# A change to a kernel

A Trainium2 kernel in Tile for eight cores. Each change is traced through the code before it is run; then its result is given, and at the end why.

## The inputs

From the reference program:

~~~python
kernel_name = 'mk_adaln_attn_ffn_d1_seqx_r4_553b1d'
~~~

The reference program's inputs, by name, type and shape, before any split over the cores:

~~~text
x: bfloat16 [8, 512, 256]
cond_1024: bfloat16 [8, 256]
L0_cond_Wx: bfloat16 [256, 256]
L0_cond_Wh: bfloat16 [256, 256]
L0_cond_b: bfloat16 [256]
L0_attn_A_log: bfloat16 [64]
L0_attn_D: bfloat16 [256]
L0_attn_C_re: bfloat16 [256, 64]
L0_attn_C_im: bfloat16 [256, 64]
L0_attn_log_dt: bfloat16 [256]
L0_cond2_W_f: bfloat16 [256, 256]
L0_cond2_b_f: bfloat16 [256]
L0_cond2_W_i: bfloat16 [256, 256]
L0_cond2_b_i: bfloat16 [256]
L0_cond2_W_h: bfloat16 [256, 256]
L0_cond2_b_h: bfloat16 [256]
L0_ffn_router_w: bfloat16 [256, 16]
L0_ffn_router_b: bfloat16 [16]
L0_ffn_w_gate: bfloat16 [16, 256, 352]
L0_ffn_w_up: bfloat16 [16, 256, 352]
L0_ffn_w_down: bfloat16 [16, 352, 256]
L0_ffn_sw_gate: bfloat16 [256, 352]
L0_ffn_sw_up: bfloat16 [256, 352]
L0_ffn_sw_down: bfloat16 [352, 256]
~~~

## The kernel

This version passes the check below.

~~~python
import ml_dtypes
import numpy as np
import concourse.bass as bass
import concourse.tile as tile
from concourse import mybir
from concourse.kernels.custom_comms.mesh import tile_mesh_allgather_device
from concourse.replica_groups import get_cc_xor_peer_info
F32, F16, BF = mybir.dt.float32, mybir.dt.float16, mybir.dt.bfloat16
U32, U16, I32 = mybir.dt.uint32, mybir.dt.uint16, mybir.dt.int32
AF = mybir.ActivationFunctionType
OP = mybir.AluOpType
AX = mybir.AxisListType
SYNC = mybir.DependencyInfo(mybir.DependencyClass.Sync, mybir.DependencyReason.DATA)
NOSYNC = mybir.DependencyInfo(mybir.DependencyClass.NoSync, mybir.DependencyReason.SCHED_ONLY)
GROUPS = [list(range(8))]
ALL = ("core_a", "core_b", "hbm")
WARM = 18
NSEG = 64
E = 16
NT = 23
CAP = 640.0
TOL = 2.0 ** -8
NFIX = 16
LATE = 3
OOB = 2000.0
def input_shard_spec():
    return {
        "x": (ALL, None, None),
        "cond_1024": (ALL, None),
        "L0_attn_C_re": (ALL, None),
        "L0_attn_log_dt": (ALL,),
    }
def _tables():
    p = np.arange(128)
    base = 8 * (p % 64) + p // 64
    kk = np.arange(512)
    fwd = np.zeros((128, 4, 1024), np.float16)
    for g in range(4):
        t = base + 2 * g
        ang = np.pi * ((t[:, None] * (2 * kk[None, :] + 1)) % 2048) / 1024.0
        fwd[:, g, :512] = np.cos(ang)
        fwd[:, g, 512:] = np.sin(ang)
    l = np.arange(512)
    inv = np.zeros((128, 8, 512), np.float16)
    for q in range(4):
        k = 128 * q + p
        ang = np.pi * ((l[None, :] * (2 * k[:, None] + 1)) % 2048) / 1024.0
        inv[:, q, :] = np.cos(ang)
        inv[:, 4 + q, :] = np.sin(ang)
    return fwd, inv, base.astype(np.float32)
def kernel(tc, ins, outs):
    nc = tc.nc
    V, S, P, G, D = nc.vector, nc.scalar, nc.tensor, nc.gpsimd, nc.sync
    fwd_np, inv_np, base_np = _tables()
    fwd_d = nc.inline_tensor(fwd_np, name="dft_fwd")
    inv_d = nc.inline_tensor(inv_np, name="dft_inv")
    eyeb_d = nc.inline_tensor(np.eye(128).astype(ml_dtypes.bfloat16), name="eye_b")
    c_tri, c_base, c_row, c_iota, c_thr, c_tau, c_dst, c_g2, c_p = 0, 128, 256, 384, 400, 404, 428, 432, 440
    cst_np = np.zeros((128, 441), np.float32)
    cst_np[:, c_tri:c_tri + 128] = np.triu(np.ones((128, 128)), 1)
    cst_np[:, c_base:c_base + 128] = base_np
    cst_np[:, c_row:c_row + 128] = np.arange(128)
    cst_np[:, c_iota:c_iota + E] = np.arange(E)
    cst_np[:, c_thr:c_thr + 4] = 128 * np.arange(4)
    cst_np[:, c_tau:c_tau + NT] = np.arange(NT)
    cst_np[:, c_dst:c_dst + 4] = 8 * np.arange(128)[:, None] + 2 * np.arange(4)[None, :] + 1 - OOB
    cst_np[:, c_g2:c_g2 + 8] = (np.arange(2)[:, None] + 2 * np.arange(4)[None, :]).reshape(8)
    cst_np[:, c_p] = np.arange(128)
    cst_d = nc.inline_tensor(cst_np, name="consts")
    lower = (np.arange(8)[None, :] < np.arange(8)[:, None]).astype(np.float32)
    mask_d = nc.inline_tensor(np.tile(lower, (1, 128)), name="lowmask")
    xin, out = ins["x"], outs[0]
    pid = nc.sync.partition_id()
    with tc.sbuf_pool(name="sb", bufs=1) as sb, tc.sbuf_pool(name="wk", bufs=2) as wk, \
            tc.psum_pool(name="ps", bufs=1) as ps:
        turns = []
        def pt(tag, shape=(128, 512), dt=F32, name=None):
            if tag == "u":
                tag = "bk"[len(turns) % 2]
                turns.append(tag)
            return ps.tile(list(shape), dt, tag=tag, bufs=2, name=name or "ps_" + tag)
        x_t = sb.tile([128, 4, 256], BF, name="x_t")
        D.dma_start(out=x_t[:], in_=xin[0].rearrange("(i p) d -> p i d", p=128))
        eyeb = sb.tile([128, 128], BF, name="eyeb")
        S.dma_start(out=eyeb[:], in_=eyeb_d[:, :])
        Wx = sb.tile([128, 2, 256], BF, name="Wx")
        D.dma_start(out=Wx[:], in_=ins["L0_cond_Wx"].rearrange("(k p) h -> p k h", p=128))
        Wh = sb.tile([128, 2, 256], BF, name="Wh")
        S.dma_start(out=Wh[:], in_=ins["L0_cond_Wh"].rearrange("(k p) h -> p k h", p=128))
        brow = sb.tile([128, 256], BF, name="brow")
        G.memset(brow[:], 0.0)
        row0 = sb.tile([2, 128], BF, name="row0")
        D.dma_start(out=row0[:], in_=ins["cond_1024"][0].rearrange("(k p) -> k p", p=128))
        G.dma_start(out=brow[0:1, :], in_=ins["L0_cond_b"].rearrange("(o d) -> o d", o=1))
        dtb = sb.tile([128, 16], BF, name="dtb")
        alb = sb.tile([128, 1], BF, name="alb")
        for h in range(2):
            D.dma_start(out=alb[64 * h:64 * h + 64, :], in_=ins["L0_attn_A_log"].rearrange("(n o) -> n o", o=1))
            D.dma_start(out=dtb[64 * h:64 * h + 64, :],
                        in_=ins["L0_attn_log_dt"][16 * h:16 * h + 16].rearrange("(o m) -> o m", o=1).to_broadcast([64, 16]))
        rows = sb.tile([8, 128], BF, name="rows")
        for i, n in enumerate(["L0_attn_D", "L0_cond2_b_f", "L0_cond2_b_i", "L0_cond2_b_h"]):
            G.dma_start(out=rows[2 * i:2 * i + 2, :], in_=ins[n].rearrange("(k p) -> k p", p=128))
        cst = sb.tile([128, 441], F32, name="cst")
        D.dma_start(out=cst[:], in_=cst_d[:, :])
        C16 = sb.tile([16, 2, 64], BF, name="C16")
        G.dma_start(out=C16[:], in_=ins["L0_attn_C_re"].rearrange("(h m) n -> m h n", h=2))
        fwd = sb.tile([128, 4, 1024], F16, name="fwd", tag="fwd")
        D.dma_start(out=fwd[:], in_=fwd_d[:, :, :])
        gw_n = {}
        for n in ("W_f", "W_i", "W_h"):
            gw_n[n] = sb.tile([128, 2, 256], BF, name="n" + n)
            D.dma_start(out=gw_n[n][:], in_=ins["L0_cond2_" + n].rearrange("(k p) d -> p k d", p=128))
        inv = sb.tile([128, 8, 512], F16, name="inv", tag="inv")
        D.dma_start(out=inv[:], in_=inv_d[:, :, :])
        lmask = sb.tile([128, 8], F32, name="lmask")
        D.dma_start(out=lmask[:], in_=mask_d[bass.ds(pid, 1), :].rearrange("o (p r) -> (o p) r", p=128))
        rw = sb.tile([128, 2, E], BF, name="rw")
        D.dma_start(out=rw[:], in_=ins["L0_ffn_router_w"].rearrange("(k p) e -> p k e", p=128))
        rbp = sb.tile([128, E], BF, name="rbp")
        G.memset(rbp[:], 0.0)
        D.dma_start(out=rbp[0:1, :], in_=ins["L0_ffn_router_b"].rearrange("(o e) -> o e", o=1))
        wg = sb.tile([128, E + 1, 2, 352], BF, name="wg")
        wu = sb.tile([128, E + 1, 2, 352], BF, name="wu")
        wd = sb.tile([128, E + 1, 3, 256], BF, name="wd")
        G.memset(wd[96:128, :, 2, :], 0.0)
        for (t, n) in ((wg, "gate"), (wu, "up")):
            D.dma_start(out=t[:, E, :, :], in_=ins["L0_ffn_sw_" + n].rearrange("(k p) f -> p k f", p=128))
        D.dma_start(out=wd[:, E, 0:2, :], in_=ins["L0_ffn_sw_down"][0:256].rearrange("(k p) f -> p k f", p=128))
        D.dma_start(out=wd[0:96, E, 2, :], in_=ins["L0_ffn_sw_down"][256:352])
        for e in range(E):
            D.dma_start(out=wg[:, e, :, :], in_=ins["L0_ffn_w_gate"][e].rearrange("(k p) f -> p k f", p=128))
            D.dma_start(out=wu[:, e, :, :], in_=ins["L0_ffn_w_up"][e].rearrange("(k p) f -> p k f", p=128))
            D.dma_start(out=wd[:, e, 0:2, :], in_=ins["L0_ffn_w_down"][e, 0:256].rearrange("(k p) f -> p k f", p=128))
            if e % 4 == 3:
                D.dma_start(out=wd[0:96, e - 3:e + 1, 2, :], in_=ins["L0_ffn_w_down"][e - 3:e + 1, 256:352].rearrange("e p f -> p e f"))
        ones_s = sb.tile([128, 128], BF, name="ones_s")
        V.memset(ones_s[:], 1.0)
        ones4 = sb.tile([128, 256], BF, name="ones4")
        V.memset(ones4[:], 1.0)
        zero = sb.tile([128, 512], F32, name="zero")
        G.memset(zero[:], 0.0)
        rw32 = sb.tile([128, 2, E], F32, name="rw32")
        G.tensor_copy(out=rw32[:], in_=rw[:])
        epsb = sb.tile([128, 1], F32, name="epsb")
        V.memset(epsb[:], 1e-8)
        xP = sb.tile([128, 2, 8, NSEG + 3], BF, name="xP")
        V.memset(xP[:, :, :, 0:3], 0.0)
        xT = xP[:, :, :, 3:]
        for h in range(2):
            px = pt("a", (128, 512), BF, "px")
            for i in range(4):
                P.transpose(px[:, 128 * i:128 * i + 128], x_t[:, i, 128 * h:128 * h + 128], eyeb[:])
            dst, src = xT[:, h].rearrange("p s k -> p k s"), px[:].rearrange("p (k s) -> p k s", s=8)
            if h:
                S.activation(out=dst, in_=src, func=AF.Copy)
            else:
                V.tensor_copy(out=dst, in_=src)
        h0v = sb.tile([128, 2], F32, name="h0v")
        vec = sb.tile([128, 8], F32, name="vec")
        Dv, bfv, biv, bhv = (vec[:, 2 * i:2 * i + 2] for i in range(4))
        eyeh = sb.tile([128, 128], F16, name="eyeh")
        V.tensor_copy(out=eyeh[:], in_=eyeb[:])
        hA = [sb.tile([128, 2, 2, 32], F16, name=f"hs{i}") for i in range(2)]
        uT = sb.tile([128, 2, 8, NSEG], F16, name="uT")
        latest = {}
        def seq(engine, inst):
            if engine in latest:
                tc.add_manual_dep(inst.ins, latest[engine].ins.name, NOSYNC, reason="in the order written")
            latest[engine] = inst
            return inst
        def mm(*args, **kw):
            return seq("PE", P.matmul(*args, skip_group_check=True, **kw))
        def turn_pe(*args):
            return seq("PE", P.transpose(*args))
        def act(**kw):
            return seq("ACT", S.activation(**kw))
        u4 = sb.tile([128, 4, 256], F16, name="u4")
        todo = []
        def fft_turn(U, g):
            pu = pt("a", (128, 256), F16, "pu")
            for h in range(2):
                turn_pe(pu[:, 128 * h:128 * h + 128],
                        uT[:, h, 2 * g:2 * g + 2, :].rearrange("p s k -> p (s k)"), eyeh[:])
            V.tensor_copy(out=u4[:, g, :], in_=pu[:])
            todo.extend((U, g, q) for q in (0, 4, 1, 5, 2, 6, 3, 7))
        def fft_queue(n):
            for U, g, q in todo[:n]:
                mm(U[q % 4][:, q // 4, :], lhsT=fwd[:, g, 128 * q:128 * q + 128], rhs=u4[:, g, :],
                   start=(g == 0 and q < 4), stop=(g == 3))
            del todo[:n]
        trib = sb.tile([128, 128], BF, name="trib")
        V.tensor_copy(out=trib[:], in_=cst[:, c_tri:c_tri + 128])
        i128 = sb.tile([128, 128], BF, name="i128")
        V.tensor_copy(out=i128[:], in_=cst[:, c_row:c_row + 128])
        alpha = sb.tile([128, 1], F32, name="alpha")
        dts = sb.tile([128, 16], F32, name="dts")
        nad = sb.tile([128, 16], F32, name="nad")
        arg2 = sb.tile([128, 16, 2, 4], F32, name="arg2")
        E2r = sb.tile([128, 16, 2, 4], F32, name="E2r")
        E2 = sb.tile([128, 16, 2, 2, 4], F16, name="E2")
        V.memset(E2[:], 0.0)
        E1 = sb.tile([128, 16, 2, 64], F16, name="E1", tag="e4")
        Kt = sb.tile([128, 4, 32], F16, name="Kt")
        Kmy = sb.tile([128, 256], F16, name="Kmy")
        Kall = sb.tile([128, 8, 256], F16, name="Kall")
        gwT = {}
        diagD = sb.tile([128, 2, 128], BF, name="diagD")
        def k_scales():
            pv = pt("k", (128, 8), BF, "pv")
            turn_pe(pv[:], rows[:], eyeb[0:8, 0:8])
            V.tensor_copy(out=vec[:], in_=pv[:])
            pc = pt("k", (128, 16), BF, "pc")
            turn_pe(pc[:], C16[:].rearrange("m h n -> m (h n)"), eyeb[0:16, 0:16])
            act(out=alpha[:], in_=alb[:], func=AF.Exp)
            act(out=dts[:], in_=dtb[:], func=AF.Exp)
            V.tensor_scalar(out=nad[:], in0=dts[:], scalar1=alpha[:], scalar2=-1.0, op0=OP.mult, op1=OP.mult)
            V.tensor_tensor(out=arg2[:].rearrange("p m s g -> p m (s g)"), in0=nad[:].unsqueeze(2).to_broadcast([128, 16, 8]),
                            in1=cst[:, c_g2:c_g2 + 8].unsqueeze(1).to_broadcast([128, 16, 8]), op=OP.mult)
            return pc
        def k_phases(pc):
            act(out=E2r[:], in_=arg2[:], func=AF.Exp)
            for h in range(2):
                half = slice(64 * h, 64 * h + 64)
                V.tensor_tensor(out=E2[half, :, h].rearrange("p m s g -> p m (s g)"), in0=E2r[half].rearrange("p m s g -> p m (s g)"),
                                in1=pc[half].unsqueeze(2).to_broadcast([64, 16, 8]), op=OP.mult)
        def k_rates(c):
            arg1 = wk.tile([128, 2, 64], F32, name="arg1", bufs=3)
            V.tensor_tensor(out=arg1[:], in0=nad[:, 2 * c:2 * c + 2].unsqueeze(2).to_broadcast([128, 2, 64]),
                            in1=cst[:, c_base:c_base + 64].unsqueeze(1).to_broadcast([128, 2, 64]), op=OP.mult)
            act(out=E1[:, 2 * c:2 * c + 2, 0, :], in_=arg1[:], func=AF.Exp)
            V.tensor_copy(out=E1[:, 2 * c:2 * c + 2, 1, :], in_=E1[:, 2 * c:2 * c + 2, 0, :])
        kps = {}
        def k_times(part):
            if part == 0:
                kps["pk"] = pt("k", (128, 16, 2, 2, 4), F32, "pk")
            pk = kps["pk"]
            for m in range(4 * part, 4 * part + 4):
                mm(pk[:, m].rearrange("p h s g -> p (h s g)"), lhsT=E1[:, m].rearrange("p s k -> p (s k)"),
                   rhs=E2[:, m].rearrange("p h s g -> p (h s g)"), start=(m == 0), stop=(m == 15))
            if part == 3:
                for s2 in range(2):
                    half = slice(64 * s2, 64 * s2 + 64)
                    for h in range(2):
                        V.tensor_copy(out=Kt[half, :, 16 * h:16 * h + 16].rearrange("p g m -> p m g"), in_=pk[half, :, h, s2, :])
        def k_spectrum(part):
            if part == 0:
                kps["pkf"] = pt("k", (128, 8, 32), F32, "pkf")
            pkf = kps["pkf"]
            for q in (part,):
                for g in range(4):
                    mm(pkf[:, q, :], lhsT=fwd[:, g, 128 * q:128 * q + 128], rhs=Kt[:, g, :],
                       start=(q == 0 and g == 0), stop=(g == 3))
            if part == 7:
                V.tensor_scalar(out=Kmy[:], in0=pkf[:].rearrange("p q m -> p (q m)"), scalar1=1.0 / 512.0, scalar2=None, op0=OP.mult)
                tile_mesh_allgather_device(tc, Kall[:], Kmy[:], "R p f -> S p R f", replica_groups=GROUPS)
        def gate_weights(n):
            gwT[n] = sb.tile([128, 2, 256], BF, name="T" + n)
            pw = pt("a", (128, 2, 256), BF, "pw")
            for k in range(2):
                for h in range(2):
                    turn_pe(pw[:, k, 128 * h:128 * h + 128], gw_n[n][:, h, 128 * k:128 * k + 128], eyeb[:])
            V.tensor_copy(out=gwT[n][:], in_=pw[:])
        xw = [pt("t", (128, 8, 2, 32), F32, f"xw{i}") for i in range(2)]
        def x_part(i, part):
            m, k = part // 3, part % 3
            if k < 2:
                mm(xw[i][:, :, m, :], lhsT=Wx[:, k, 128 * m:128 * m + 128], rhs=xT[:, k, :, 32 * i:32 * i + 32],
                   start=(part == 0), stop=False)
            else:
                mm(xw[i][:, :, m, :], lhsT=brow[:, 128 * m:128 * m + 128], rhs=ones4[:].rearrange("p (s k) -> p s k", k=32),
                   start=False, stop=False)
        between = {2 * j: [] for j in range(WARM + 9)}
        between.update({2 * j + 1: [] for j in range(WARM + 9)})
        def at(j, i, f, *args):
            between[2 * j + i].append(lambda: f(*args))
        def scales():
            kps["pc"] = k_scales()
        at(2, 1, scales)
        at(4, 0, lambda: k_phases(kps["pc"]))
        for c in range(8):
            at(4 + (c + 1) // 2, (c + 1) % 2, k_rates, c)
        for c in range(6):
            at(11 + c, 1, x_part, 0, c)
            at(4 + c, 1, x_part, 1, c)
        for c in range(4):
            at(8 + c, 0, k_times, c)
        for c in range(8):
            at(12 + c, 0, k_spectrum, c)
        U = []
        def start_fft():
            U.extend(pt("u", (128, 2, 256), F32, f"U{i}") for i in range(4))
        at(WARM + 2, 1, start_fft)
        at(WARM, 0, gate_weights, "W_f")
        at(WARM, 1, gate_weights, "W_i")
        at(WARM + 1, 0, gate_weights, "W_h")
        for g in range(4):
            at(WARM + 2 * g + 2, 1, fft_turn, U, g)
            if g < 3:
                for b in range(4):
                    at(WARM + 2 * g + 3 + b // 2, b % 2, fft_queue, 2)
        def fill(i, j, m):
            if m == 0:
                pr[i, j // 2] = pt("ab"[i], (128, 2, 2, 32), F32, "pr")
            o = pr[i, j // 2][:, :, m, :]
            c = 3 + (j - WARM) // 8 + 32 * i
            s = (j - WARM) % 8
            for k in range(2):
                mm(o, lhsT=Wx[:, k, 128 * m:128 * m + 128], rhs=xP[:, k, s:s + 2, c:c + 32], start=(m == 0 and k == 0), stop=False)
            mm(o, lhsT=brow[:, 128 * m:128 * m + 128], rhs=ones_s[:, 0:64].rearrange("p (s k) -> p s k", s=2), start=False, stop=False)
        guess = sb.tile([128, 2, NSEG], F16, name="guess")
        prev = None
        pr = {}
        for i in range(2):
            for m in range(2):
                fill(i, 0, m)
        for j in range(WARM + 8):
            a = max(0, -(-(WARM - j) // 8))
            d = j - WARM
            nxt = hA[(j + 1) % 2]
            if j == WARM:
                G.tensor_copy(out=guess[:].rearrange("p m (h k) -> p h m k", h=2), in_=prev[:])
            for i in range(2):
                c0 = a if i == 0 else 0
                pre = pr[i, j // 2][:, j % 2] if j < WARM else xw[i][:, d]
                if prev is not None:
                    for k in range(2):
                        for m in range(2):
                            mm(pre[:, m, c0:], lhsT=Wh[:, k, 128 * m:128 * m + 128], rhs=prev[:, i, k, c0:],
                               start=False, stop=(k == 1))
                act(out=nxt[:, i, :, c0:], in_=pre[:, :, c0:], func=AF.Tanh)
                if j >= WARM:
                    V.tensor_copy(out=uT[:, :, d, 32 * i:32 * i + 32], in_=nxt[:, i])
                if j // 2 * 2 + 2 < WARM:
                    fill(i, j // 2 * 2 + 2, j % 2)
                if i == 1 and j == 0:
                    ph = pt("t", (128, 2), BF, "ph")
                    turn_pe(ph[:], row0[:], eyeb[0:2, 0:2])
                    V.tensor_copy(out=h0v[:], in_=ph[:])
                    for t in hA:
                        V.tensor_copy(out=t[:, 0, :, 0:3], in_=h0v[:].unsqueeze(2).to_broadcast([128, 2, 3]))
                for f in between[2 * j + i]:
                    f()
            prev = nxt
        for f in between[2 * (WARM + 8)] + between[2 * (WARM + 8) + 1]:
            f()
        fft_queue(32)
        for h in range(2):
            V.tensor_scalar(out=diagD[:, h, :], in0=eyeb[:], scalar1=Dv[:, h:h + 1], scalar2=None, op0=OP.mult)
        gap = sb.tile([128, 2, NSEG - 1], F32, name="gap")
        G.tensor_tensor(out=gap[:], in0=guess[:, :, 1:NSEG], in1=uT[:, :, 7, 0:NSEG - 1], op=OP.subtract)
        G.tensor_tensor(out=gap[:], in0=gap[:], in1=gap[:], op=OP.mult)
        worst = sb.tile([128, 1], F32, name="worst")
        V.reduce_max(out=worst[:], in_=gap[:].rearrange("p m k -> p (m k)"), axis=AX.X)
        bad = sb.tile([128, 1], BF, name="bad")
        V.tensor_scalar(out=bad[:], in0=worst[:], scalar1=TOL * TOL, scalar2=None, op0=OP.is_gt)
        pbad = pt("t", (1, 1), F32, "pbad")
        P.matmul(pbad[:], lhsT=bad[:], rhs=ones_s[:, 0:1], start=True, stop=True)
        nbad = sb.tile([1, 1], I32, name="nbad")
        V.tensor_copy(out=nbad[:], in_=pbad[:])
        apart = nc.values_load(nbad[:], min_val=0, max_val=128,
                               skip_runtime_bounds_check_because="a count of at most 128 partitions")
        Us = sb.tile([128, 4, 2, 256], F16, name="Us", tag="e4")
        Y = sb.tile([128, 2, 4, 256], F16, name="Y", tag="Y")
        x1 = sb.tile([128, 2, 512], F16, name="x1")
        dummy = sb.tile([1, 4], F32, name="dummy")
        def conv(U, preload):
            if preload:
                S.activation(out=dummy[:, 0:1], in_=uT[0:1, 0, 7, 63:64], func=AF.Sigmoid)
            x1p = [pt("a", (128, 512), F32, "x1p") for h in range(2)]
            for h in range(2):
                P.matmul(x1p[h][:], lhsT=eyeb[:], rhs=xT[:, h].rearrange("p s k -> p k s"), start=True, stop=False)
                P.matmul(x1p[h][:], lhsT=diagD[:, h, :], rhs=uT[:, h].rearrange("p s k -> p k s"), start=False, stop=False)
            for i in range(4):
                S.activation(out=Us[:, i], in_=U[i][:], func=AF.Copy)
                uu = Us[:, i].rearrange("p c (r m) -> p c r m", m=32)
                kc, ks = (Kall[:, :, 32 * q:32 * q + 32].unsqueeze(1).to_broadcast([128, 2, 8, 32]) for q in (i, 4 + i))
                tA = wk.tile([128, 2, 256], F16, name="tA")
                tB = wk.tile([128, 2, 256], F16, name="tB")
                V.tensor_tensor(out=tA[:].rearrange("p c (r m) -> p c r m", m=32), in0=uu, in1=kc, op=OP.mult)
                (G if i % 2 == 1 else V).tensor_tensor(out=tB[:].rearrange("p c (r m) -> p c r m", m=32), in0=uu, in1=ks, op=OP.mult)
                V.tensor_tensor(out=Y[:, 0, i], in0=tA[:, 0], in1=tB[:, 1], op=OP.subtract)
                V.tensor_tensor(out=Y[:, 1, i], in0=tB[:, 0], in1=tA[:, 1], op=OP.add)
            if preload:
                scrap = pt("t", (128, 512), F32, "scrap")
                for i in range(3):
                    P.matmul(scrap[:], lhsT=eyeh[:], rhs=Us[:, i].rearrange("p c m -> p (c m)"), start=True, stop=True)
            for i in range(4):
                for c in range(2):
                    for h in range(2):
                        P.matmul(x1p[h][:], lhsT=Y[:, c, i, 128 * h:128 * h + 128], rhs=inv[:, 4 * c + i, :],
                                 start=False, stop=(i == 3 and c == 1))
            S.activation(out=x1[:, 0], in_=x1p[0][:], func=AF.Copy)
            V.tensor_copy(out=x1[:, 1], in_=x1p[1][:])
        conv(U, True)
        with tc.If(apart > 0):
            hc = sb.tile([128, 2], F16, name="hc")
            V.tensor_copy(out=hc[:], in_=h0v[:])
            with tc.For_i(0, NSEG) as kk:
                for s in range(8):
                    pr1 = pt("a", (128, 2), F32, "pr1")
                    for m in range(2):
                        cols = slice(128 * m, 128 * m + 128)
                        for k in range(2):
                            P.matmul(pr1[:, m:m + 1], lhsT=Wx[:, k, cols], rhs=xT[:, k, s, bass.ds(kk, 1)],
                                     start=(m == 0 and k == 0), stop=False, skip_group_check=True)
                        P.matmul(pr1[:, m:m + 1], lhsT=brow[:, cols], rhs=ones_s[:, 0:1], start=False, stop=False,
                                 skip_group_check=True)
                        for k in range(2):
                            P.matmul(pr1[:, m:m + 1], lhsT=Wh[:, k, cols], rhs=hc[:, k:k + 1], start=False, stop=(k == 1),
                                     skip_group_check=True)
                    S.activation(out=hc[:], in_=pr1[:], func=AF.Tanh)
                    V.tensor_copy(out=uT[:, :, s, bass.ds(kk, 1)], in_=hc[:].unsqueeze(2))
            U = [pt("u", (128, 2, 256), F32, f"V{i}") for i in range(4)]
            for g in range(4):
                fft_turn(U, g)
            fft_queue(32)
            conv(U, False)
        hT = sb.tile([128, 2, 512], F32, name="hT", tag="Y")
        hi = sb.tile([128, 2, 512], F16, name="hi")
        gt = sb.tile([128, 16, 512], F32, name="gt", tag="big")
        sf, si, gs, tc1, lnf, L, Gs, Q = ([gt[:, 2 * n + m, :] for m in range(2)] for n in range(8))
        Pn, r = si, Gs
        for m in range(2):
            pg = {}
            for n, tg in (("W_f", "u"), ("W_i", "u"), ("W_h", "t")):
                pg[n] = pt(tg, (128, 512), F32, "pg" + n)
                for k in range(2):
                    P.matmul(pg[n][:], lhsT=gwT[n][:, k, 128 * m:128 * m + 128], rhs=x1[:, k, :],
                             start=(k == 0), stop=(k == 1))
            S.activation(out=sf[m], in_=pg["W_f"][:], func=AF.Sigmoid, bias=bfv[:, m:m + 1])
            last_sig = S.activation(out=si[m], in_=pg["W_i"][:], func=AF.Sigmoid, bias=biv[:, m:m + 1])
            V.scalar_tensor_tensor(out=gs[m], in0=sf[m], scalar=epsb[:], in1=si[m], op0=OP.add, op1=OP.add)
            V.scalar_tensor_tensor(out=sf[m], in0=gs[m], scalar=epsb[:], in1=sf[m], op0=OP.mult, op1=OP.add)
            V.scalar_tensor_tensor(out=tc1[m], in0=pg["W_h"][:], scalar=bhv[:, m:m + 1], in1=si[m],
                                   op0=OP.add, op1=OP.mult)
        load_ln = S.preload_act_table_set("natural_log_exp_and_others")
        tc.add_manual_dep(load_ln.ins, last_sig.ins.name, NOSYNC, reason="one table switch")
        for m in range(2):
            ln = S.activation(out=gs[m], in_=gs[m], func=AF.Ln)
            tc.add_manual_dep(ln.ins, load_ln.ins.name, NOSYNC, reason="one table switch")
            ln = S.activation(out=lnf[m], in_=sf[m], func=AF.Ln)
            tc.add_manual_dep(ln.ins, load_ln.ins.name, NOSYNC, reason="one table switch")
            V.tensor_tensor_scan(out=L[m], data0=lnf[m], data1=gs[m], initial=0.0, op0=OP.add, op1=OP.subtract)
        for m in range(2):
            S.activation(out=r[m], in_=gs[m], func=AF.Exp, scale=-1.0)
            G.tensor_tensor(out=tc1[m], in0=tc1[m], in1=r[m], op=OP.mult)
            (G if m else V).tensor_tensor(out=sf[m], in0=sf[m], in1=r[m], op=OP.mult)
        for m in range(2):
            S.activation(out=Pn[m], in_=L[m], func=AF.Exp, scale=-1.0, bias=L[m][:, 511:512])
            S.activation(out=Q[m], in_=L[m], func=AF.Exp)
        for m in range(2):
            V.tensor_tensor_scan(out=Gs[m], data0=tc1[m], data1=sf[m], initial=0.0, op0=OP.add, op1=OP.mult)
            V.tensor_tensor(out=Gs[m], in0=Gs[m], in1=Pn[m], op=OP.mult)
            V.scalar_tensor_tensor(out=hT[:, m], in0=Q[m], scalar=h0v[:, m:m + 1], in1=Gs[m], op0=OP.mult, op1=OP.add)
            S.activation(out=hi[:, m], in_=hT[:, m], func=AF.Copy)
        pl = pt("t", (128, 4, E), F32, "pl")
        for i in range(4):
            P.matmul(pl[:, i, :], lhsT=ones_s[:], rhs=rbp[:], start=(i == 0), stop=False, skip_group_check=True)
        for k in range(2):
            for i in range(4):
                last_pl = P.matmul(pl[:, i, :], lhsT=hT[:, k, 128 * i:128 * i + 128], rhs=rw32[:, k, :],
                         start=False, stop=(k == 1), skip_group_check=True)
        htok = sb.tile([128, 4, 256], F16, name="htok")
        pht = pt("a", (128, 4, 256), F16, "pht")
        for k in range(2):
            for i in range(4):
                x = P.transpose(pht[:, i, 128 * k:128 * k + 128], hi[:, k, 128 * i:128 * i + 128], eyeh[:])
                tc.add_manual_dep(x.ins, last_pl.ins.name, NOSYNC, reason="router first")
        for i2 in range(2):
            S.activation(out=htok[:, 2 * i2:2 * i2 + 2, :], in_=pht[:, 2 * i2:2 * i2 + 2, :], func=AF.Copy)
        m8 = sb.tile([128, 4, 8], F32, name="m8")
        i8 = sb.tile([128, 4, 8], U32, name="i8")
        for i in range(4):
            V.max(out=m8[:, i, :], in_=pl[:, i, :])
        for i in range(4):
            V.max_index(out=i8[:, i, :], in_max=m8[:, i, :], in_values=pl[:, i, :])
        ix = sb.tile([128, 2, 4], F32, name="ix")
        V.tensor_copy(out=ix[:], in_=i8[:, :, 0:2].rearrange("p i k -> p k i"))
        iota = cst[:, c_iota:c_iota + E]
        oh = sb.tile([128, 2, 4, E], F32, name="oh")
        V.tensor_tensor(out=oh[:], in0=iota.unsqueeze(1).unsqueeze(1).to_broadcast([128, 2, 4, E]),
                        in1=ix[:].unsqueeze(3).to_broadcast([128, 2, 4, E]), op=OP.is_equal)
        Mb = sb.tile([128, 4, E], BF, name="Mb")
        V.tensor_tensor(out=Mb[:], in0=oh[:, 0], in1=oh[:, 1], op=OP.add)
        ptot = pt("a", (128, E), F32, "ptot")
        for i in range(4):
            P.matmul(ptot[:], lhsT=ones_s[:], rhs=Mb[:, i, :], start=(i == 0), stop=(i == 3))
        ppos = pt("t", (128, 4, E), F32, "ppos")
        P.matmul(ppos[:], lhsT=trib[:], rhs=Mb[:], start=True, stop=False, skip_group_check=True)
        for i in range(3):
            for i2 in range(i + 1, 4):
                last_pos = P.matmul(ppos[:, i2, :], lhsT=ones_s[:], rhs=Mb[:, i, :], start=False, stop=(i == 2), skip_group_check=True)
        gtm = sb.tile([128, E, 4], F32, name="gtm")
        V.tensor_tensor(out=gtm[:], in0=ptot[:].unsqueeze(2).to_broadcast([128, E, 4]),
                        in1=cst[:, c_thr:c_thr + 4].unsqueeze(1).to_broadcast([128, E, 4]), op=OP.is_gt)
        ntl = sb.tile([128, E], F32, name="ntl")
        V.reduce_sum(out=ntl[:], in_=gtm[:], axis=AX.X)
        tend = sb.tile([128, E], F32, name="tend")
        V.tensor_tensor_scan(out=tend[:], data0=ntl[:], data1=zero[:, 0:E], initial=0.0, op0=OP.add, op1=OP.add)
        gst = sb.tile([128, E], F32, name="gst")
        V.tensor_tensor(out=gst[:], in0=tend[:], in1=ntl[:], op=OP.subtract)
        gsl = sb.tile([128, 4, E], F32, name="gsl")
        V.scalar_tensor_tensor(out=gsl[:], in0=gst[:].unsqueeze(1).to_broadcast([128, 4, E]), scalar=128.0, in1=ppos[:],
                               op0=OP.mult, op1=OP.add)
        etm = sb.tile([128, E], F32, name="etm")
        V.tensor_scalar(out=etm[:], in0=tend[:], scalar1=cst[:, c_p:c_p + 1], scalar2=None, op0=OP.is_le)
        etc = sb.tile([128, 1], F32, name="etc")
        V.reduce_sum(out=etc[:], in_=etm[:], axis=AX.X)
        etb = sb.tile([128, 1], BF, name="etb")
        V.tensor_copy(out=etb[:], in_=etc[:])
        pet = pt("a", (1, 32), F32, "pet")
        P.matmul(pet[:], lhsT=etb[:], rhs=eyeb[:, 0:32], start=True, stop=True)
        slot = sb.tile([128, 2, 4], F32, name="slot")
        tmp = sb.tile([128, 2, 4, E], F32, name="slot_tmp")
        V.tensor_tensor(out=tmp[:], in0=oh[:], in1=gsl[:].unsqueeze(1).to_broadcast([128, 2, 4, E]), op=OP.mult)
        V.reduce_sum(out=slot[:], in_=tmp[:], axis=AX.X)
        eti = sb.tile([1, NT], I32, name="eti")
        V.tensor_copy(out=eti[:], in_=pet[:, 0:NT])
        firsts = {}
        def tile_slots(t0, t1):
            n = t1 - t0
            tau = cst[:, c_tau + t0:c_tau + t1]
            aa = sb.tile([128, 2, n, 4], F32, name=f"aa{t0}")
            for k in range(2):
                V.scalar_tensor_tensor(out=aa[:, k], in0=tau.unsqueeze(2).to_broadcast([128, n, 4]), scalar=-128.0,
                                       in1=slot[:, k].unsqueeze(1).to_broadcast([128, n, 4]), op0=OP.mult, op1=OP.add)
            V.scalar_tensor_tensor(out=aa[:], in0=aa[:], scalar=-128.0, in1=aa[:], op0=OP.mult, op1=OP.max)
            last = V.tensor_tensor(out=stau[:, t0:t1], in0=aa[:, 0], in1=aa[:, 1], op=OP.min)
            in0t = sb.tile([128, n, 4], F32, name=f"in0t{t0}")
            V.tensor_tensor(out=in0t[:], in0=aa[:, 0], in1=aa[:, 1], op=OP.is_lt)
            firsts[t0] = in0t
            V.tensor_tensor(out=rdst[:, t0:t1], in0=cst[:, c_dst:c_dst + 4].unsqueeze(1).to_broadcast([128, n, 4]), in1=in0t[:],
                            op=OP.subtract)
            return last
        stau = sb.tile([128, NT, 4], BF, name="stau")
        rdst = sb.tile([128, NT, 4], F16, name="rdst")
        routed = tile_slots(0, NFIX)
        def load_experts(t0, t1):
            _, regs = nc.values_load_multi_w_load_instructions(
                eti[0:1, t0:t1], engines=[mybir.EngineType.PE], min_val=0, max_val=E,
                skip_runtime_bounds_check_because="a count of at most 16 thresholds")
            return list(regs)
        ev = dict(zip(range(NFIX), load_experts(0, NFIX)))
        ET = mybir.EngineType
        def tile_exists(t):
            return nc.values_load(eti[0:1, t:t + 1], engines=[ET.PE, ET.Activation, ET.DVE, ET.Pool], min_val=0, max_val=E,
                                  skip_runtime_bounds_check_because="a count of at most 16 thresholds") < E
        more = tile_exists(NFIX)
        cnt = sb.tile([128, E], F32, name="cnt")
        x = V.tensor_copy(out=cnt[:], in_=ptot[:])
        tc.add_manual_dep(x.ins, routed.ins.name, NOSYNC, reason="routing first")
        call = sb.tile([128, 8, E], F32, name="call")
        tile_mesh_allgather_device(tc, call[:], cnt[:], "R p f -> S p R f", replica_groups=GROUPS)
        dl = sb.tile([128, 4, E], F32, name="dl")
        x = V.tensor_tensor(out=dl[:], in0=pl[:], in1=m8[:, :, 0:1].to_broadcast([128, 4, E]), op=OP.subtract)
        ex = sb.tile([128, 4, E], F32, name="ex")
        last_exp = S.activation(out=ex[:], in_=dl[:], func=AF.Exp)
        basep = sb.tile([128, 4, 256], F32, name="basep", tag="e4")
        acts = sb.tile([128, 3, 512], BF, name="acts")
        for f in range(3):
            w_f = min(128, 352 - 128 * f)
            pgt = pt("u", (128, 512), F32, "pgt")
            pup = pt("u", (128, 512), F32, "pup")
            for (pp_, w_) in ((pgt, wg), (pup, wu)):
                for k in range(2):
                    x = P.matmul(pp_[0:w_f, :], lhsT=w_[:, E, k, 128 * f:128 * f + w_f], rhs=hi[:, k, :], start=(k == 0), stop=(k == 1))
                    tc.add_manual_dep(x.ins, (last_pl if f < 1 else last_pos).ins.name, NOSYNC, reason="routing first")
            sg = wk.tile([128, 512], BF, name="sg", bufs=2)
            sl = S.activation(out=sg[0:w_f, :], in_=pgt[0:w_f, :], func=AF.Silu)
            tc.add_manual_dep(sl.ins, last_exp.ins.name, NOSYNC, reason="one table switch")
            su = wk.tile([128, 512], BF, name="su", bufs=2)
            S.activation(out=su[0:w_f, :], in_=pup[0:w_f, :], func=AF.Copy)
            G.tensor_tensor(out=acts[0:w_f, f, :], in0=su[0:w_f, :], in1=sg[0:w_f, :], op=OP.mult)
        comb = nc.dram_tensor("comb", [1024, 256], BF)
        for h in range(2):
            D.dma_start(out=comb[512 * h:512 * h + 512, :].rearrange("(p r) c -> p (r c)", p=128), in_=zero[:].bitcast(BF))
        acts5 = [sb.tile([128, 384], BF, name=f"act{i}") for i in range(5)]
        for t in acts5:
            G.memset(t[:, 352:384], 0.0)
        pidx = pt("t", (128, NT, 2), F32, "pidx")
        P.matmul(pidx[:].rearrange("p t c -> p (t c)"), lhsT=zero[:, 0:64].bitcast(BF), rhs=zero[:, 0:NT].bitcast(BF),
                 start=True, stop=False, skip_group_check=True)
        scat = []
        late = sb.tile([128, 4 + 6 * LATE, 128], F16, name="late", tag="fwd")
        toks = late[:, 0:4, :]
        for i in range(4):
            x = V.tensor_scalar(out=toks[:, i, :], in0=i128[:], scalar1=4.0, scalar2=float(i), op0=OP.mult, op1=OP.add)
            tc.add_manual_dep(x.ins, routed.ins.name, NOSYNC, reason="routing first")
        turned, late_y = {}, {}
        wsel = sb.tile([128, LATE, 4, 2], F16, name="wsel")
        def is_late(t):
            return NFIX - LATE <= t < NFIX
        def work(t, shape, dt, name, bufs):
            return wk.tile(shape, dt, name=name, bufs=bufs) if t < NFIX else wk.tile(shape, dt, name=name + "_over", bufs=1)
        def dispatch(t):
            Pm = work(t, [128, 4, 128], F16, "Pm", 3)
            V.tensor_tensor(out=Pm[:], in0=i128[:].unsqueeze(1).to_broadcast([128, 4, 128]),
                            in1=stau[:, t, :].unsqueeze(2).to_broadcast([128, 4, 128]), op=OP.is_equal)
            pxs = pt("a", (128, 2, 128), F32, "pxs")
            for k in range(2):
                for i in range(4):
                    P.matmul(pxs[:, k, :], lhsT=htok[:, i, 128 * k:128 * k + 128], rhs=Pm[:, i, :],
                             start=(k == 0 and i == 0), stop=(i == 3), skip_group_check=True)
            for i in range(4):
                n = 2 if is_late(t) else 1
                P.matmul(pidx[:, t, 0:n], lhsT=Pm[:, i, :], rhs=wsel[:, t - NFIX + LATE, i, :] if is_late(t) else rdst[:, t, i:i + 1],
                         start=False, stop=(i == 3), skip_group_check=True)
            Xs = work(t, [128, 2, 128], BF, "Xs", 3)
            S.activation(out=Xs[:], in_=pxs[:], func=AF.Copy)
            return Xs
        def upgate(t, Xs):
            pgt = pt("u", (128, 352), F32, "pgt")
            pup = pt("u", (128, 352), F32, "pup")
            for (pp_, w_) in ((pgt, wg), (pup, wu)):
                for k in range(2):
                    P.matmul(pp_[:], lhsT=Xs[:, k, :], rhs=w_[:, bass.ds(ev[t], 1), k, :].rearrange("p o f -> p (o f)"),
                             start=(k == 0), stop=(k == 1))
            sg = work(t, [128, 352], BF, "sgr", 3)
            S.activation(out=sg[:], in_=pgt[:], func=AF.Silu)
            act = acts5[t % 3] if t < NFIX else acts5[3 + t % 2]
            V.tensor_tensor(out=act[:, 0:352], in0=pup[:], in1=sg[:], op=OP.mult)
            return act,
        def turn(t, act):
            pat = pt("t", (128, 3, 128), BF, "pat")
            for f in range(3):
                P.transpose(pat[:, f, :], act[:, 128 * f:128 * f + 128], eyeb[:])
            actT = work(t, [128, 3, 128], BF, "actT", 3)
            V.tensor_copy(out=actT[:], in_=pat[:])
            if is_late(t):
                l0 = 4 + 6 * (t - NFIX + LATE)
                tok = wk.tile([128, 1], U32, name="tok", bufs=2)
                tokf = wk.tile([128, 1], F32, name="tokf", bufs=2)
                V.tensor_scalar(out=tok[:], in0=pidx[:, t, 0:1], scalar1=OOB, scalar2=None, op0=OP.add)
                V.tensor_scalar(out=tok[:], in0=tok[:], scalar1=1, scalar2=None, op0=OP.logical_shift_right)
                V.tensor_copy(out=tokf[:], in_=tok[:])
                turned[t] = late[:, l0:l0 + 4, :]
                V.tensor_scalar(out=turned[t], in0=toks, scalar1=tokf[:], scalar2=None, op0=OP.is_equal)
            return actT,
        def down(t, actT):
            py = pt("a", (128, 256), F32, "py")
            for f in range(3):
                P.matmul(py[:], lhsT=actT[:, f, :], rhs=wd[:, bass.ds(ev[t], 1), f, :].rearrange("p o f -> p (o f)"),
                         start=(f == 0), stop=(f == 2))
            if is_late(t):
                wsl = wk.tile([128, 1], F32, name="wsl", bufs=LATE)
                V.tensor_copy(out=wsl[:], in_=pidx[:, t, 1:2])
                l0 = 8 + 6 * (t - NFIX + LATE)
                late_y[t] = late[:, l0:l0 + 2, :].rearrange("p a c -> p (a c)")
                S.activation(out=late_y[t], in_=py[:], func=AF.Copy, scale=wsl[:])
                return
            dsti = work(t, [128, 1], U32, "dsti", 4)
            V.tensor_scalar(out=dsti[:], in0=pidx[:, t, 0:1], scalar1=OOB, scalar2=None, op0=OP.add)
            ysb = work(t, [128, 256], BF, "ysb", 4)
            S.activation(out=ysb[:], in_=py[:], func=AF.Copy)
            scat.append(G.indirect_dma_start(out=comb[:, :], out_offset=bass.IndirectOffsetOnAxis(ap=dsti[:], axis=0),
                                             in_=ysb[:], in_offset=None, bounds_check=1023, oob_is_err=False))
        def shared_down(i2):
            po = pt("u", (128, 2, 256), F32, "po")
            for ii in range(2):
                i = 2 * i2 + ii
                for k in range(2):
                    P.matmul(po[:, ii, 128 * k:128 * k + 128], lhsT=x1[:, k, 128 * i:128 * i + 128], rhs=eyeh[:],
                             start=(ii == 0 and k == 0), stop=False, skip_group_check=True)
                    P.matmul(po[:, ii, 128 * k:128 * k + 128], lhsT=hi[:, k, 128 * i:128 * i + 128], rhs=eyeh[:],
                             start=False, stop=False, skip_group_check=True)
                for f in range(3):
                    w_f = min(128, 352 - 128 * f)
                    P.matmul(po[:, ii, :], lhsT=acts[0:w_f, f, 128 * i:128 * i + 128], rhs=wd[0:w_f, E, f, :],
                             start=False, stop=(f == 2), skip_group_check=True)
            S.activation(out=basep[:, 2 * i2:2 * i2 + 2, :], in_=po[:], func=AF.Copy)
        def experts(t0, t1, i0, i1, st):
            for it in range(i0, i1):
                if t0 <= it - 3:
                    down(it - 3, *st.pop(it - 3))
                if t0 <= it - 2 < t1:
                    st[it - 2] = turn(it - 2, *st[it - 2])
                if t0 <= it - 1 < t1:
                    st[it - 1] = upgate(it - 1, st[it - 1])
                if it < t1:
                    st[it] = dispatch(it)
                if it in (1, 2):
                    shared_down(it - 1)
        st = {}
        experts(0, NFIX, 0, NFIX - LATE, st)
        Z = sb.tile([128, 4], F32, name="Z")
        zi = V.reduce_sum(out=Z[:], in_=ex[:], axis=AX.X)
        tc.add_manual_dep(zi.ins, routed.ins.name, NOSYNC, reason="routing first")
        t2e = sb.tile([128, 4, E], F32, name="t2e")
        zi = V.tensor_tensor(out=t2e[:], in0=ex[:], in1=oh[:, 1], op=OP.mult)
        tc.add_manual_dep(zi.ins, routed.ins.name, NOSYNC, reason="routing first")
        e2 = sb.tile([128, 4], F32, name="e2")
        V.reduce_sum(out=e2[:], in_=t2e[:], axis=AX.X)
        den = sb.tile([128, 4], F32, name="den")
        V.scalar_tensor_tensor(out=den[:], in0=Z[:], scalar=1e-9, in1=e2[:], op0=OP.mult, op1=OP.add)
        V.tensor_scalar(out=den[:], in0=den[:], scalar1=1.0, scalar2=None, op0=OP.add)
        v = sb.tile([128, 2, 4], F32, name="v")
        V.reciprocal(out=v[:, 0, :], in_=den[:])
        V.tensor_tensor(out=v[:, 1, :], in0=v[:, 0, :], in1=e2[:], op=OP.mult)
        offm = sb.tile([128, E, 8], F32, name="offm")
        V.tensor_tensor(out=offm[:], in0=call[:].rearrange("p r e -> p e r"),
                        in1=lmask[:].unsqueeze(1).to_broadcast([128, E, 8]), op=OP.mult)
        off = sb.tile([128, E], F32, name="off")
        V.reduce_sum(out=off[:], in_=offm[:], axis=AX.X)
        pos = sb.tile([128, 4, E], F32, name="pos")
        V.scalar_tensor_tensor(out=pos[:], in0=gst[:].unsqueeze(1).to_broadcast([128, 4, E]), scalar=-128.0, in1=gsl[:],
                               op0=OP.mult, op1=OP.add)
        V.tensor_tensor(out=pos[:], in0=pos[:], in1=off[:].unsqueeze(1).to_broadcast([128, 4, E]), op=OP.add)
        V.tensor_scalar(out=pos[:], in0=pos[:], scalar1=CAP, scalar2=None, op0=OP.is_lt)
        wt = sb.tile([128, 2, 4], F32, name="wt")
        V.tensor_tensor(out=tmp[:], in0=oh[:], in1=pos[:].unsqueeze(1).to_broadcast([128, 2, 4, E]), op=OP.mult)
        V.reduce_sum(out=wt[:], in_=tmp[:], axis=AX.X)
        V.tensor_tensor(out=wt[:], in0=wt[:], in1=v[:], op=OP.mult)
        dgw = sb.tile([128, 2, 4, 128], F16, name="dgw")
        for k in range(2):
            for i in range(4):
                V.tensor_scalar(out=dgw[:, k, i, :], in0=eyeh[:], scalar1=wt[:, k, i:i + 1], scalar2=None, op0=OP.mult)
        w01 = sb.tile([128, 4], F32, name="w01")
        V.tensor_tensor(out=w01[:], in0=wt[:, 0], in1=wt[:, 1], op=OP.subtract)
        wl = sb.tile([128, LATE, 4], F32, name="wl")
        V.tensor_tensor(out=wl[:], in0=firsts[0][:, NFIX - LATE:], in1=w01[:].unsqueeze(1).to_broadcast([128, LATE, 4]), op=OP.mult)
        V.tensor_copy(out=wsel[:, :, :, 0], in_=rdst[:, NFIX - LATE:NFIX, :])
        V.tensor_tensor(out=wsel[:, :, :, 1], in0=wl[:], in1=wt[:, 1].unsqueeze(1).to_broadcast([128, LATE, 4]), op=OP.add)
        def overflow(t):
            t1 = min(t + 2, NT)
            ev.update(zip(range(t, t1), load_experts(t, t1)))
            experts(t, t1, t, t1 + 3, {})
            if t1 < NT:
                with tc.If(tile_exists(t1)):
                    overflow(t1)
        with tc.If(more):
            tile_slots(NFIX, NT)
            overflow(NFIX)
        experts(0, NFIX, NFIX - LATE, NFIX, st)
        for a in range(len(scat)):
            for b in range(a):
                tc.declare_no_dep(scat[a].ins, scat[b].ins, reason="their rows are disjoint")
        crow = sb.tile([128, 8, 256], BF, name="crow", tag="inv")
        ld = D.dma_start(out=crow[:], in_=comb[:, :].rearrange("(p r) c -> p r c", p=128))
        for a in scat:
            tc.add_manual_dep(ld.ins, a.ins.name, SYNC, reason="rows scattered")
        experts(0, NFIX, NFIX, NFIX + 3, st)
        mine = sb.tile([128, 4, 256], BF, name="mine")
        last = NFIX - 1
        parts = [[(turned[t][:, i, :], late_y[t]) for t in range(NFIX - LATE, last)] for i in range(4)]
        rest = [[(dgw[:, k, i, :], crow[:, 2 * i + k, :]) for k in range(2)] + [(turned[last][:, i, :], late_y[last])] for i in range(4)]
        po = [pt("u", (128, 256), F32, "po") for i in range(4)]
        for i in range(4):
            for n, (w_, y_) in enumerate(parts[i]):
                P.matmul(po[i][:], lhsT=w_, rhs=y_, start=(n == 0), stop=False)
        for i in range(4):
            for n, (w_, y_) in enumerate(rest[i]):
                P.matmul(po[i][:], lhsT=w_, rhs=y_, start=False, stop=(n == 2))
            V.tensor_tensor(out=mine[:, i, :], in0=po[i][:], in1=basep[:, i, :], op=OP.add)
        every = sb.tile([128, 8, 4, 256], BF, name="every", tag="big")
        with tc.collective(replica_groups=GROUPS, shared_outs=[every[:]], sems=4) as cc:
            for arm in tc.SwitchCoreId([ET.Pool]):
                rank = arm.logical % 8
                def to_first(r):
                    return get_cc_xor_peer_info(arm.logical - rank + r, r, node_id_4=arm.node_id_4)
                peer = to_first(rank)
                for i in range(4):
                    cc.remote_dma(every[:, rank, i, :], mine[:, i, :], remote_sem=cc.sems[i],
                                  pid=peer.peer_pid, routing_id=peer.peer_routing_id, dma_engine_mask=peer.peer_dma_mask)
                if rank == 0:
                    for i in range(4):
                        cc.wait_inc(cc.sems[i], sum(to_first(r).peer_dma_mask.bit_count() for r in range(8)),
                                    acquire=[every[:, :, i, :]])
        with tc.If(pid == 0):
            for i in range(4):
                for h in range(2):
                    D.dma_start(out=out[4 * h:4 * h + 4, 128 * i:128 * i + 128].rearrange("r p c -> p r c"),
                                in_=every[:, 4 * h:4 * h + 4, i, :])
~~~

## The check

Each version is built for the chip and then run in the instruction-level simulator with its race detector on. The run must end, and the outputs must be finite and agree with the reference within bounds. A version can fail by a data race, a semaphore race, a deadlock, NaN or inf, wrong values, a read of memory that it has not written, or a refusal by the build. The simulator fills memory that was never written with NaN and refuses most reads of bytes that still belong to an earlier tile. Tile gives a tile its slot at its first write; tiles of one tag take their slots in the order in which the code first writes them, while other ready work may be reordered; a deadlock over slots is found when the kernel is built.

## Change 1, to the kernel above

~~~diff
--- before.py
+++ after.py
@@ -536,15 +536,15 @@
         stau = sb.tile([128, NT, 4], BF, name="stau")
         rdst = sb.tile([128, NT, 4], F16, name="rdst")
         routed = tile_slots(0, NFIX)
-        def load_experts(t0, t1):
+        def load_experts(t0, t1, at=None):
             _, regs = nc.values_load_multi_w_load_instructions(
-                eti[0:1, t0:t1], engines=[mybir.EngineType.PE], min_val=0, max_val=E,
+                eti[0:1, at or slice(t0, t1)], engines=[mybir.EngineType.PE], min_val=0, max_val=E,
                 skip_runtime_bounds_check_because="a count of at most 16 thresholds")
             return list(regs)
         ev = dict(zip(range(NFIX), load_experts(0, NFIX)))
         ET = mybir.EngineType
         def tile_exists(t):
-            return nc.values_load(eti[0:1, t:t + 1], engines=[ET.PE, ET.Activation, ET.DVE, ET.Pool], min_val=0, max_val=E,
+            return nc.values_load(eti[0:1, t:t + 1], engines=[ET.PE, ET.Activation, ET.DVE, ET.Pool, ET.SP], min_val=0, max_val=E,
                                   skip_runtime_bounds_check_because="a count of at most 16 thresholds") < E
         more = tile_exists(NFIX)
         cnt = sb.tile([128, E], F32, name="cnt")
@@ -593,10 +593,13 @@
             return NFIX - LATE <= t < NFIX
         def work(t, shape, dt, name, bufs):
             return wk.tile(shape, dt, name=name, bufs=bufs) if t < NFIX else wk.tile(shape, dt, name=name + "_over", bufs=1)
-        def dispatch(t):
+        rows = {}
+        def dispatch(t, tt=None):
+            at = slice(t, t + 1) if tt is None else bass.ds(tt, 1)
+            rows[t] = pidx[:, t, :] if tt is None else pt("u", (128, 2), F32, "pidx_over")[:]
             Pm = work(t, [128, 4, 128], F16, "Pm", 3)
             V.tensor_tensor(out=Pm[:], in0=i128[:].unsqueeze(1).to_broadcast([128, 4, 128]),
-                            in1=stau[:, t, :].unsqueeze(2).to_broadcast([128, 4, 128]), op=OP.is_equal)
+                            in1=stau[:, at, :].rearrange("p o i -> p (o i)").unsqueeze(2).to_broadcast([128, 4, 128]), op=OP.is_equal)
             pxs = pt("a", (128, 2, 128), F32, "pxs")
             for k in range(2):
                 for i in range(4):
@@ -604,8 +607,9 @@
                              start=(k == 0 and i == 0), stop=(i == 3), skip_group_check=True)
             for i in range(4):
                 n = 2 if is_late(t) else 1
-                P.matmul(pidx[:, t, 0:n], lhsT=Pm[:, i, :], rhs=wsel[:, t - NFIX + LATE, i, :] if is_late(t) else rdst[:, t, i:i + 1],
-                         start=False, stop=(i == 3), skip_group_check=True)
+                P.matmul(rows[t][:, 0:n], lhsT=Pm[:, i, :], rhs=wsel[:, t - NFIX + LATE, i, :] if is_late(t)
+                         else rdst[:, at, i:i + 1].rearrange("p o i -> p (o i)"),
+                         start=(tt is not None and i == 0), stop=(i == 3), skip_group_check=True)
             Xs = work(t, [128, 2, 128], BF, "Xs", 3)
             S.activation(out=Xs[:], in_=pxs[:], func=AF.Copy)
             return Xs
@@ -631,7 +635,7 @@
                 l0 = 4 + 6 * (t - NFIX + LATE)
                 tok = wk.tile([128, 1], U32, name="tok", bufs=2)
                 tokf = wk.tile([128, 1], F32, name="tokf", bufs=2)
-                V.tensor_scalar(out=tok[:], in0=pidx[:, t, 0:1], scalar1=OOB, scalar2=None, op0=OP.add)
+                V.tensor_scalar(out=tok[:], in0=rows[t][:, 0:1], scalar1=OOB, scalar2=None, op0=OP.add)
                 V.tensor_scalar(out=tok[:], in0=tok[:], scalar1=1, scalar2=None, op0=OP.logical_shift_right)
                 V.tensor_copy(out=tokf[:], in_=tok[:])
                 turned[t] = late[:, l0:l0 + 4, :]
@@ -644,13 +648,13 @@
                          start=(f == 0), stop=(f == 2))
             if is_late(t):
                 wsl = wk.tile([128, 1], F32, name="wsl", bufs=LATE)
-                V.tensor_copy(out=wsl[:], in_=pidx[:, t, 1:2])
+                V.tensor_copy(out=wsl[:], in_=rows[t][:, 1:2])
                 l0 = 8 + 6 * (t - NFIX + LATE)
                 late_y[t] = late[:, l0:l0 + 2, :].rearrange("p a c -> p (a c)")
                 S.activation(out=late_y[t], in_=py[:], func=AF.Copy, scale=wsl[:])
                 return
             dsti = work(t, [128, 1], U32, "dsti", 4)
-            V.tensor_scalar(out=dsti[:], in0=pidx[:, t, 0:1], scalar1=OOB, scalar2=None, op0=OP.add)
+            V.tensor_scalar(out=dsti[:], in0=rows[t][:, 0:1], scalar1=OOB, scalar2=None, op0=OP.add)
             ysb = work(t, [128, 256], BF, "ysb", 4)
             S.activation(out=ysb[:], in_=py[:], func=AF.Copy)
             scat.append(G.indirect_dma_start(out=comb[:, :], out_offset=bass.IndirectOffsetOnAxis(ap=dsti[:], axis=0),
@@ -721,16 +725,20 @@
         V.tensor_tensor(out=wl[:], in0=firsts[0][:, NFIX - LATE:], in1=w01[:].unsqueeze(1).to_broadcast([128, LATE, 4]), op=OP.mult)
         V.tensor_copy(out=wsel[:, :, :, 0], in_=rdst[:, NFIX - LATE:NFIX, :])
         V.tensor_tensor(out=wsel[:, :, :, 1], in0=wl[:], in1=wt[:, 1].unsqueeze(1).to_broadcast([128, LATE, 4]), op=OP.add)
-        def overflow(t):
-            t1 = min(t + 2, NT)
-            ev.update(zip(range(t, t1), load_experts(t, t1)))
-            experts(t, t1, t, t1 + 3, {})
-            if t1 < NT:
-                with tc.If(tile_exists(t1)):
-                    overflow(t1)
         with tc.If(more):
             tile_slots(NFIX, NT)
-            overflow(NFIX)
+            ev.update(zip([NFIX], load_experts(NFIX, NFIX + 1)))
+            experts(NFIX, NFIX + 1, NFIX, NFIX + 4, {})
+            ntiles = sb.tile([1, 1], I32, name="ntiles")
+            V.tensor_copy(out=ntiles[:], in_=tend[0:1, E - 1:E])
+            with tc.If(tile_exists(NFIX + 1)):
+                n = nc.values_load(ntiles[0:1, 0:1], min_val=NFIX + 2, max_val=NT,
+                                   skip_runtime_bounds_check_because="tiles of 1024 assignments to 16 experts")
+                with tc.For_i(NFIX + 1, n) as tt:
+                    t = NFIX + 1
+                    ev[t], = load_experts(tt, tt + 1, bass.ds(tt, 1))
+                    down(t, *turn(t, *upgate(t, dispatch(t, tt))))
+            pass
         experts(0, NFIX, NFIX - LATE, NFIX, st)
         for a in range(len(scat)):
             for b in range(a):
~~~

### Trace

1. The diff in order.
 - `load_experts`: an optional index `at` into `eti`.
 - `tile_exists`: SP joins the engines that load the flag.
 - `dispatch`: `rows = {}` is new. An optional `tt` gives dynamic indices into `stau` and `rdst`, and a `pidx_over` PSUM tile of tag "u".
 - The index matmul: it writes `rows[t]`, with `start` on its first trip when `tt` is given.
 - `turn`, `down`: they read `rows[t]` instead of `pidx[:, t]`.
 - Overflow: the nested Ifs go. Tile 16 runs alone, then an If holds `ntiles`, a load of `n` and `For_i(NFIX + 1, n)`.

2. Does `rows = {}` break `turn_pe(pv[:], rows[:], eyeb[0:8, 0:8])`? Both names are one variable of `kernel`, and `k_scales` reads it when called. The call comes from `at(2, 1, scales)`, run by `for f in between[2 * j + i]` at j=2, long before the rebinding, so it sees the [8,128] tile. `conv` and the repair loop never call `k_scales`. Kernel-level `n` and `t` are rebound too, but `gate_weights`, `fft_queue`, `dispatch` and the rest take or set their own. Closed.

3. Fixed tiles, t=0, 7, 15. `at = slice(t, t+1)`; `stau[:, at, :]` is [128,1,4], merged to [128,4], then broadcast to [128,4,128]. The values equal those of `stau[:, t, :]`. For `rdst[:, at, i:i+1]` the result is [128,1]. Does merging a size-1 dim of larger stride work? `w_[:, bass.ds(ev[t], 1), k, :].rearrange("p o f -> p (o f)")` already merges a size-1 dim of step 704 over 352 elements in the version that passes, which is the same kind of merge. `start=(tt is not None and i == 0)` is False here, so the zeroed `pidx` bank still accumulates across its columns without a clear.

4. Tile 16. `experts(16, 17, 16, 20, {})`: it=16 dispatches, 17 runs upgate, 18 turn, 19 `down(16)`; the guards on `it` in `experts` keep every other call out. `rows[16]` is `pidx[:, 16, :]`, within NT=23. `ev[16]` comes from `eti[0:1, 16:17]`. `tile_slots(NFIX, NT)` wrote `stau` and `rdst` for 16..22 first, in the same If.

5. Loop bounds. `eti[t]` counts experts with `tend <= t`; `tile_exists(17)` is true when `tend[15] > 17`, so n is at least 18, matching `min_val=NFIX + 2`. The most tiles: 512 tokens × 2 = 1024 assignments over 16 experts, 16 + floor(1008/128) = 16 + 7 = 23 = NT. `ntiles` copies `tend[0:1, 15:16]`, an integer in fp32, to int32, before the load. With n=18 there is one trip, tt=17; with n=23 the trips are 17, 18, ..., 22, the last being column 22 of 23. No access is out of bounds. The old nest covered the same tiles.

6. Do all engines that run the loop know the condition and n? `n` is loaded with no engine list, as `apart` is, and that already serves an If around a `For_i`. The two enclosing Ifs now load their flag on PE, ACT, DVE, Pool and SP. That is the five engines that meet at the back edge, so no engine skips a barrier that others wait in. SP's later work (`ld`) follows the If in order, and the zeroing of `comb` precedes it. No cycle appears.

7. One trip, tt=20. `t` is fixed at 17, so `is_late(17)` is false, `work` gives `_over` tiles, and `act` is `acts5[3 + 17 % 2]` = `acts5[4]`, whose columns 352:384 were zeroed by `G.memset`. `load_experts(tt, tt + 1, bass.ds(tt, 1))` reads `eti` at column 20 and puts a fresh register in `ev[17]`; `at or slice(...)` takes the given slice object. `upgate` and `down` use that register in range 0..16 on a dim of 17. The tuples `act,` and `actT,` unpack correctly, and `dispatch` returns the bare `Xs`, which `upgate(t, Xs)` takes.

8. PSUM in the trip. Tags a, b, k, t with two slots each make 8 banks. `pidx_over` takes one of "bk", `pgt` the other, `pup` the first again: two slots of one tag and one of the other. `pidx_over` is held until it is read into `dsti` in `down`; `pup` has the second slot, so nothing waits on it. `pxs` and `py` take "a"; `pat` takes the "t" slot that `pidx` does not hold. Three turns flip the parity of "u" afterwards; the final four `po` still land two per tag. No slot deadlock.

9. Does `start` on `pidx_over` harm `pidx`? The Trainium skill's PSUM page says the first matmul of a group clears written-bits over the whole 2 KiB bank and its quadrants. `pidx_over` has its own bank, since two live tiles do not share one. The group is i=0..3 into one column, `start` at 0 and `stop` at 3, and column 0 alone is read. Closed; column 1 is never read for t=17.

10. Consecutive trips reuse `Pm_over`, `Xs_over`, `ysb_over`, `dsti_over` with one buffer. Could the scatter of trip 17 still read `ysb` while trip 18 writes it? The default back edge is a drain and all-engine barriers with semaphore resets, and Tile tracks the tile accesses including the DMA. The Trainium skill's DMA page says only the full completion count shows data landed; that wait belongs to Tile's generated semaphores and is not printed.

11. `scat` gains one loop instruction. `declare_no_dep` pairs it with others whose destination rows are disjoint, since each slot owns one (token, k) row, and empty slots yield index OOB = 2000, above 1023. `ld` keeps a SYNC edge to it, plus its `comb` read. Each trip writes other rows.

12. Operand legality: `stau` and `eti` at a register offset on DVE and PE, 4-byte or 2-byte aligned; `rdst` as moving operand at a register offset, F16 like `Pm`. New memory is `ntiles`, a few padded bytes. Whether the builder bounds `tt` by n minus 1 is not printed.

13. Weighing: no named fault was reached. The riskiest new access is the dynamic `eti` and `stau` index by `tt`, closed by `max_val=NT` with 22 as the last trip; next is the loop scatter against the `comb` load, closed by the SYNC edge and the loop's exit. The forecast is a pass, with residual risk in how the builder takes a dynamic loop in nested Ifs.

Verdict before the run: it passes the check (chance of passing: 73 in 100).

### Result

The version passed the check.

## Why change 1 passed

A near version deadlocked:

~~~text
concourse.bass_interp.DeadlockException: Deadlock detected!
Tile pidx_over_2069 (needed by I-2046, BassTileConditionalBlock from kernel.py::734) is waiting for a slot of tag 't' of pool 'ps' (bufs=2); only 1 of that tag's slots is held (by pidx_1399), but this control-flow block can't start until as many are free as its body uses.
If the tiles on a line above must be live at the same time, raise bufs= for their tag or give some of them another tag.
Core 0, ins I-5013, BassTileRelease from test.py::544 deadlocked waiting for instruction I-2052, InstTensorLoad from kernel.py::735 to complete in instruction I-5013
[cut]
~~~

From that version to this one:

~~~diff
--- before.py
+++ after.py
@@ -545,5 +545,5 @@
         ET = mybir.EngineType
         def tile_exists(t):
-            return nc.values_load(eti[0:1, t:t + 1], engines=[ET.PE, ET.Activation, ET.DVE, ET.Pool], min_val=0, max_val=E,
+            return nc.values_load(eti[0:1, t:t + 1], engines=[ET.PE, ET.Activation, ET.DVE, ET.Pool, ET.SP], min_val=0, max_val=E,
                                   skip_runtime_bounds_check_because="a count of at most 16 thresholds") < E
         more = tile_exists(NFIX)
@@ -597,5 +597,5 @@
         def dispatch(t, tt=None):
             at = slice(t, t + 1) if tt is None else bass.ds(tt, 1)
-            rows[t] = pidx[:, t, :] if tt is None else pt("t", (128, 2), F32, "pidx_over")[:]
+            rows[t] = pidx[:, t, :] if tt is None else pt("u", (128, 2), F32, "pidx_over")[:]
             Pm = work(t, [128, 4, 128], F16, "Pm", 3)
             V.tensor_tensor(out=Pm[:], in0=i128[:].unsqueeze(1).to_broadcast([128, 4, 128]),
~~~

The easiest place to break is PSUM tag "t". `pidx` holds one of its two slots for the whole tile phase, because the late tiles read `rows[t][:, 0:1]` and `rows[t][:, 1:2]` after the overflow block. In the loop body `turn` takes `pat` from "t" too, while the index tile stays live until `dsti` reads it in `down`.

The near version also put the index tile there, with `pt("t", (128, 2), F32, "pidx_over")`. Its body then used two "t" slots with one free. The message gives the deciding rule: this control-flow block "can't start until as many are free as its body uses", with the slot "held (by pidx_1399)". The block cannot start while `pidx` is live, and `pidx` has readers written after it. The release and the load in the last line are likely stuck behind the same block.

Here `pt("u", ...)` draws from "b" and "k" alternately: `pidx_over` and `pup` need both slots of one, `pgt` one of the other, and `pat` only the free slot of "t". Nothing long-lived sits in "b" or "k" at that point, since `basep` has taken the shared `po`. The two versions also differ by `ET.SP` in `tile_exists`; the message does not concern it, and no run of that edit alone is shown.

On a chip. No chip run of this version is shown, and a pass in the simulator leaves that open.

The trace in hindsight. The forecast was right. Step 8 decided it: "`pat` takes the "t" slot that `pidx` does not hold", with `pidx_over` and `pup` in two slots of one other tag and `pgt` in the second. Recounted, that is 2 + 1 + 1 slots besides tag "a", and each fits. One detail of step 1 is false: the inner If does not hold `ntiles`, which the diff allocates and writes before `with tc.If(tile_exists(NFIX + 1))`, inside `with tc.If(more)`; the verdict does not turn on it. The step did not state the message's rule, by which this inner block can't start until as many PSUM slots are free as its body uses; its count meets that rule too. The result shows that the build accepts the index by `tt` that step 12 left open and the dynamic loop in nested Ifs of step 13; whether the simulated run entered the loop is not printed. Step 10 leaned on Tile's semaphores, which are not printed.

To carry over. When a tile moves into a runtime block or loop, count per PSUM tag one slot for every tile its body uses, live at once or not, up to `bufs`, and add the tiles held across the block that its body does not use: the message says that a block can't start until as many are free as its body uses.
